# A change to a kernel

A Trainium2 kernel in raw Bass. Each change is traced through the code before it is run; then its result is given, and at the end why.

## The inputs

From the reference program:

~~~python
kernel_name = 'mk_audio_tower_d1_tok_audfeat256_r4_e2315c'
~~~

The reference program's inputs, by name, type and shape:

~~~text
x: float32 [32, 375, 64]
L0_tok_score_proj: float32 [64, 1]
L0_attn_qkv_w: float32 [192, 64]
L0_attn_qkv_b: float32 [192]
L0_attn_proj_w: float32 [64, 64]
L0_attn_proj_b: float32 [64]
L0_attn_logit_scale: float32 [8]
L0_attn_mlp1_w: float32 [96, 2]
L0_attn_mlp1_b: float32 [96]
L0_attn_mlp2_w: float32 [8, 96]
L0_attn_mlp2_b: float32 [8]
L0_ffn_gamma: float32 [64]
L0_ffn_beta: float32 [64]
L0_ffn_Wr: float32 [64, 8]
L0_ffn_br: float32 [8]
L0_ffn_W1: float32 [8, 64, 128]
L0_ffn_b1: float32 [8, 128]
L0_ffn_W2: float32 [8, 128, 64]
L0_ffn_b2: float32 [8, 64]
~~~

## The kernel

This version passes the check below. Parts that the changes do not touch are left out, as marked.

~~~python
import concourse.bass as bass
from concourse import mybir
from contextlib import ExitStack
B, N, C = 32, 375, 64
NSEL = N // 2
H, D = 8, 8
E, HID = 8, 128
META = 96
HALF = (NSEL + 1) // 2
LQ = 2 * HALF
REST = NSEL - HALF
TP, TC = 125, 3
REL = LQ + NSEL - 1
KSCALE = 16.0
WSCALE = 64.0
QW = 32
NCH, CB = 8, 4
CT = 2 * CB
EPS = 1e-5
MAGIC = float(0x5F3759DF)
class Batch:
    def __init__(self, pair, rest):
        self.pair, self.rest = pair, rest
    def __add__(self, d):
        return Batch(self.pair, self.rest + d)
    @property
    def n(self):
        return 2 * self.pair + self.rest
    @property
    def buf(self):
        return self.rest % 2
    @property
    def turn(self):
        return self.pair + self.rest // 2
    def within(self, count):
        return not isinstance(self.pair, int) or 0 <= self.n < count
def passed(eng, sem, value):
    if not isinstance(value, int) or value > 0:
        eng.wait_ge(sem, value)
def held(eng, sem, value, spare):
    passed(eng, sem, value)
    eng.sem_inc(spare, 1)
def audio_tower(nc, x, score_proj, qkv_w, qkv_b, proj_w, proj_b, logit_scale, mlp1_w, mlp1_b,
                mlp2_w, mlp2_b, gamma, beta, Wr, br, W1, b1, W2, b2, rel_log, out):
    f32, f16, i32 = mybir.dt.float32, mybir.dt.float16, mybir.dt.int32
    ALU, ACT, AX = mybir.AluOpType, mybir.ActivationFunctionType, mybir.AxisListType
    bias_dram = nc.dram_tensor("bias_scratch", (3, H, HALF, REL), f16, kind="Internal").ap()
    ctx = ExitStack()
    with ctx:
        def sb(name, shape, dt=f32):
            return ctx.enter_context(nc.sbuf_tensor(name, shape, dt))
        def ps(name, banks):
            return ctx.enter_context(nc.psum_tensor(name, [128, 512 * banks], f32))
        def sem(name):
            return ctx.enter_context(nc.semaphore(name))
        ident = sb("ident", [128, 128])
        ident16 = sb("ident16", [128, 128], f16)
        before = sb("before", [TP, TC, N])
        tiny = sb("tiny", [TP, N])
        place_i = sb("place_i", [TP, LQ], i32)
        place = sb("place", [TP, LQ])
# ... lines 62 to 66 left out
        qk_scale = sb("qk_scale", [HALF, 2, 2, H])
        ls = sb("ls", [HALF, H])
        rel = sb("rel", [2, 2 * REL])
        m1t = sb("m1t", [2, META])
        m1b = sb("m1b", [META, 1])
        m2t = sb("m2t", [META, H])
        m2rep = sb("m2rep", [META, H, 128])
        m2b = sb("m2b", [128, H])
        m2bs = sb("m2bs", [128, H])
        hid = sb("hid", [META, 2 * REL])
        hT = sb("hT", [HID, 2, E, CT * HALF])
        hT_flat = hT[0:HALF, :, :, :].rearrange("p b e n -> p (b e n)")
        dist = hT_flat[:, 0:2 * H * REL].rearrange("p (r h w) -> p r h w", r=2, h=H)
        dist16 = hT_flat[:, 2 * H * REL:2 * H * REL + 3 * H * REL // 2].bitcast(f16).rearrange("p (r h w) -> p r h w", r=3, h=H)
        bias_q = sb("bias_q", [128, 2, H, NSEL], f16)
        bias_k = sb("bias_k", [128, 2, 2, H, LQ], f16)
        X = sb("X", [TP, 2, TC, C + 1])
# ... lines 84 to 90 left out
        stats = sb("stats", [HALF, 2, 6])
        mv = sb("mv", [HALF, 2, 2, 2])
        xn = sb("xn", [HALF, 2, C])
        xnT = sb("xnT", [C + 1, LQ])
        qkv = sb("qkv", [HALF, 2, 2, 3 * C])
        sq = sb("sq", [HALF, 2, 2 * C])
        nv = sb("nv", [HALF, 4 * H + 2])
        ni = sb("ni", [HALF, 4 * H + 2], i32)
        ny = sb("ny", [HALF, 4 * H + 2])
# ... lines 100 to 102 left out
        stack = sb("stack", [HALF, 2, 2, 2, H, QW], f16)
        qT1 = sb("qT1", [128, 2, 2, LQ], f16)
        kT = sb("kT", [128, 2, 2, 4, LQ], f16)
        qT2 = sb("qT2", [128, 2, LQ], f16)
        V = sb("V", [128, 2, 2, H, QW])
        P = sb("P", [128, 4, 4, LQ])
        oT = sb("oT", [128, 2, LQ])
        rz = sb("rz", [HALF, 16])
        on = sb("on", [HALF, 2, C])
        onT = sb("onT", [C + 1, LQ])
        hsel = sb("hsel", [HALF, B, 2, C])
# ... lines 114 to 120 left out
        ones16 = sb("ones16", [1, HALF], f16)
# ... lines 122 to 126 left out
        prio_i = sb("prio_i", [HALF, E], i32)
        prio = sb("prio", [HALF, E])
# ... lines 129 to 155 left out
        s2 = ps("s2", 4)
        MA = ps("MA", 1)
        MB = ps("MB", 1)
        MA16 = MA[:, :].bitcast(f16)
        MC = s2[:, 1024:1536]
# ... lines 161 to 170 left out
        S = {n: sem(n) for n in names}
# ... lines 172 to 180 left out
        spare = sem("spare")
        out_done = [out_done0, out_done1]
        x_v = x.rearrange("b (p c) f -> b p c f", c=TC)
        FIRST, LAST = 2, B - 6
        def steps(eng, step):
            for t in range(-5, FIRST):
                step(Batch(0, t))
            with eng.Fori(FIRST // 2, LAST // 2) as k:
                step(Batch(k, 0))
                step(Batch(k, 1))
            for t in range(LAST, B + 1):
                step(Batch(0, t))
        def chunk_steps(eng, step):
            for c in range(-2, 2):
                step(Batch(0, c))
            with eng.Fori(1, (NCH - 2) // 2) as k:
                step(Batch(k, 0))
                step(Batch(k, 1))
            for c in range(NCH - 2, NCH):
                step(Batch(0, c))
        block = ctx.enter_context(nc.Block())
        @block.sync
        def _(sp):
            def load_x(b):
                passed(sp, gathered, b.n - 1)
                sp.dma_start(X[:, b.buf, :, 0:C], x_v[b.n, :, :, :]).then_inc(x_loaded[b.buf], 16)
            sp.dma_start(wscore[:, :], score_proj.rearrange("f o -> o f").broadcast_to([TP, C])).then_inc(c_wscore, 16)
            load_x(Batch(0, 0))
            load_x(Batch(0, 1))
            for tile in range(2):
                for part in range(2):
                    src = bass.AP(bias_dram.tensor, bias_dram.offset + part * H * HALF * REL + NSEL - 1 - HALF * tile,
                                  [[REL - 1, HALF - tile], [HALF * REL, H], [1, LQ]])
                    if tile == 0 and part == 0:
                        sp.wait_ge(bias_stored, 16)
                    sp.dma_start(bias_k[0:HALF - tile, tile, part, :, :], src).then_inc(bias_loaded, 16)
                src = bass.AP(bias_dram.tensor, bias_dram.offset + 2 * H * HALF * REL + NSEL - HALF * tile,
                              [[REL - 1, HALF], [HALF * REL, H], [1, NSEL]])
                sp.dma_start(bias_q[0:HALF, tile, :, :], src).then_inc(bias_loaded, 16)
            with sp.Fori(1, B // 2) as k:
                load_x(Batch(k, 0))
                load_x(Batch(k, 1))
            def store(c):
                if not c.within(NCH):
                    return
                sp.wait_ge(y_dve, 24 * (c.n + 1))
                for half, rows in ((0, HALF), (1, REST)):
                    dst = out[bass.ds(c.n * CB, CB), half * HALF:half * HALF + rows, :].rearrange("b p f -> p b f")
                    src = yo[0:rows, c.buf, :, :].rearrange("p (b t) f -> p b t f", t=2)[:, :, half, :]
                    sp.dma_start(dst, src).then_inc(out_done[c.buf], 16)
            chunk_steps(sp, store)
            sp.wait_ge(out_done[0], 16 * NCH)
            sp.wait_ge(out_done[1], 16 * NCH)
        @block.gpsimd
        def _(pool):
            nc.gpsimd.memset(ident[:, :], 0.0).then_inc(const_pool, 1)
            nc.gpsimd.memset(tiny[:, :], -1e-37).then_inc(const_pool, 1)
            nc.gpsimd.iota(place_i[:, :], pattern=[[1, LQ]], base=0, channel_multiplier=0).then_inc(const_pool, 1)
            nc.gpsimd.iota(prio_i[:, :], pattern=[[-1, E]], base=E, channel_multiplier=0).then_inc(const_pool, 1)
            pool.wait_ge(const_pool, 4)
            nc.gpsimd.affine_select(out=ident[:, :], in_=ident[:, :], compare_op=ALU.not_equal, fill=1.0,
                                    base=0, pattern=[[-1, 128]], channel_multiplier=1).then_inc(const_pool, 1)
            for c in range(TC):
                nc.gpsimd.affine_select(out=before[:, c, :], in_=tiny[:, :], compare_op=ALU.is_gt, fill=0.0,
                                        base=c, pattern=[[-1, TC], [-3, TP]],
                                        channel_multiplier=TC).then_inc(const_pool, 1)
            def newton(sems, count, base, y, v, t):
                for r in range(3):
                    nc.gpsimd.tensor_tensor(t, y, y, ALU.mult).then_inc(sems, 1)
                    pool.wait_ge(sems, base + 4 * r + 1)
                    nc.gpsimd.tensor_tensor(t, t, v, ALU.mult).then_inc(sems, 1)
                    held(pool, sems, base + 4 * r + 2, spare)
                    nc.gpsimd.tensor_scalar(t, t, -0.5, 1.5, ALU.mult, ALU.add).then_inc(sems, 1)
                    pool.wait_ge(sems, base + 4 * r + 3)
                    nc.gpsimd.tensor_tensor(y, y, t, ALU.mult).then_inc(sems, 1)
                    if r < 2 or count > 12:
                        pool.wait_ge(sems, base + 4 * r + 4)
            def step(t):
                b = t + 1
                if b.within(B):
                    pool.wait_ge(qkv_out, 2 * (b.n + 1))
                    held(pool, pv_done, 4 * (b.n - 1), spare)
                    for tile in range(2):
# ... lines 264 to 272 left out
                if b.within(B):
                    pool.wait_ge(rank_done, TC * (b.n + 1))
                    held(pool, gathered, b.n - 1, spare)
                    for c in range(TC):
                        nc.gpsimd.tensor_scalar(onehot[:, b.buf, c, :], place[:, :], rank[:, b.buf, c:c + 1],
                                                None, ALU.is_equal).then_inc(onehot_done, 1)
                turn = t + 4
                if turn.within(B + 1):
                    pool.wait_ge(norm_steps, 5 * (turn.n + 1))
                    newton(newton_done, 13, 13 * turn.n, ny[:, :], nv[:, :], nt[:, :])
                    passed(pool, stack_dve, 3 * turn.n - 5)
                    nc.gpsimd.tensor_tensor(qk_factor[:, :], ny[:, 0:4 * H],
                                            qk_scale[:, :, :, :].rearrange("p t q h -> p (t q h)"),
                                            ALU.mult).then_inc(newton_done, 1)
            pool.wait_ge(const_dve, CONST_DVE)
            pool.wait_ge(const_act, CONST_ACT)
            steps(pool, step)
            def bc(v):
                return v.rearrange("p (t o) -> p t o", o=1).broadcast_to([HALF, CT, C])
            def rows(v):
                return v.rearrange("p (o f) -> p o f", o=1).broadcast_to([HALF, CT, C])
            def chunk(c):
# ... lines 295 to 299 left out
                for again in range(2):
                    pool.wait_ge(n_stat, 38 * b.n + 19 * (again + 1))
                    newton(n_pool, 13, at + 14 * again, n_y[:, :], n_v[:, :], n_t[:, :])
                    src = h4 if again == 0 else n_x[:, :, :]
# ... lines 304 to 308 left out
                    else:
                        nc.gpsimd.tensor_tensor(n_z[:, :, :], n_z[:, :, :], bc(n_y[:, :]), ALU.mult).then_inc(n_pool, 1)
                        pool.wait_ge(n_pool, at + 28)
                nc.gpsimd.tensor_tensor(n_z[:, :, :], n_z[:, :, :], rows(gam[:, :]), ALU.mult).then_inc(n_pool, 1)
                pool.wait_ge(n_pool, at + 29)
                passed(pool, n_hi, b.n)
                nc.gpsimd.tensor_tensor(n_x[:, :, :], n_z[:, :, :], rows(bet[:, :]), ALU.add).then_inc(n_pool, 1)
                pool.wait_ge(n_pool, at + 30)
                pool.wait_ge(n_hi, b.n + 1)
                nc.gpsimd.tensor_tensor(xs[:, :, C:2 * C], n_x[:, :, :], xs[:, :, 0:C],
                                        ALU.subtract).then_inc(n_pool, 1)
            pool.wait_ge(h_done, B)
            chunk_steps(pool, chunk)
        @block.scalar
        def _(act):
            for half in range(2):
                act.dma_start(w_raw[:, half, :], qkv_w[half * META:(half + 1) * META, :]).then_inc(c_qkvw, 16)
            act.dma_start(w_qkv[C:C + 1, :], qkv_b.rearrange("(o n) -> o n", o=1)).then_inc(c_qkvb, 16)
            act.dma_start(wp_raw[:, :], proj_w).then_inc(c_projw, 16)
            act.dma_start(w_proj[C:C + 1, :], proj_b.rearrange("(o n) -> o n", o=1)).then_inc(c_projb, 16)
            act.dma_start(ls[:, :], logit_scale.rearrange("(o n) -> o n", o=1).broadcast_to([HALF, H])).then_inc(c_ls, 16)
            act.dma_start(rel[:, :], rel_log).then_inc(c_rel, 16)
            act.dma_start(m1t[:, :], mlp1_w.rearrange("m c -> c m"), allow_slow_non_contiguous=True).then_inc(c_mlp, 16)
            act.dma_start(m1b[:, :], mlp1_b.rearrange("(m o) -> m o", o=1)).then_inc(c_mlp, 16)
            act.dma_start(m2t[:, :], mlp2_w.rearrange("h m -> m h"), allow_slow_non_contiguous=True).then_inc(c_mlp, 16)
            act.dma_start(m2b[:, :], mlp2_b.rearrange("(o n) -> o n", o=1).broadcast_to([128, H])).then_inc(c_mlp, 16)
            act.wait_ge(c_mlp, 64)
            for r in range(2):
                act.wait_ge(const_pe, r + 1)
                nc.scalar.activation(hid[:, r * REL:(r + 1) * REL], s1[0:META, 512 * r:512 * r + REL], ACT.Relu,
                                     bias=m1b[:, :]).then_inc(const_act, 1)
            act.wait_ge(const_pe, 5)
            nc.scalar.activation(w_qkv[0:C, 0:META], MA[0:C, 0:META], ACT.Copy).then_inc(const_act, 1)
            nc.scalar.activation(w_qkv[0:C, META:2 * META], MA[0:C, META:2 * META], ACT.Copy).then_inc(const_act, 1)
            nc.scalar.activation(w_proj[0:C, :], MA[0:C, 192:192 + C], ACT.Copy).then_inc(const_act, 1)
            act.wait_ge(const_dve, 1)
            for half in range(2):
                nc.scalar.activation(qk_scale[:, half, 0, :], ls[:, :], ACT.Exp).then_inc(const_act, 1)
            act.wait_ge(const_dve, 2)
            for n in range(2 * H):
                r, h = n // H, n % H
                act.wait_ge(const_pe, 6 + n)
                nc.scalar.activation(dist[:, r, h, :], s2[0:HALF, 512 * (n % 4):512 * (n % 4) + REL], ACT.Identity,
                                     bias=m2bs[0:HALF, h:h + 1], scale=KSCALE).then_inc(const_act, 1)
            act.dma_start(w1raw[0:C, :, :], W1.rearrange("e d h -> d e h")).then_inc(c_moe, 16)
            act.dma_start(w1raw[C:2 * C, :, :], W1.rearrange("e d h -> d e h")).then_inc(c_moe, 16)
            act.dma_start(wr_raw[0:C, :], Wr).then_inc(c_moe, 16)
            act.dma_start(wr_raw[C:2 * C, :], Wr).then_inc(c_moe, 16)
            act.dma_start(w2[:, :, :], W2.rearrange("e h d -> h e d")).then_inc(c_moe, 16)
            act.dma_start(b1raw[:, :], b1).then_inc(c_moe, 16)
            act.dma_start(b2raw[:, :], b2.rearrange("(o e) d -> o (e d)", o=1)).then_inc(c_moe, 16)
            act.dma_start(br_b[:, :], br.rearrange("(o n) -> o n", o=1).broadcast_to([HALF, E])).then_inc(c_moe, 16)
            act.dma_start(gam[:, :], gamma.rearrange("(o n) -> o n", o=1).broadcast_to([HALF, C])).then_inc(c_moe, 16)
            act.dma_start(bet[:, :], beta.rearrange("(o n) -> o n", o=1).broadcast_to([HALF, C])).then_inc(c_moe, 16)
            act.wait_ge(const_dve, 5)
            act.dma_start(bias_dram.rearrange("r h p w -> p (r h) w"),
                          dist16.rearrange("p r h w -> p (r h) w")).then_inc(bias_stored, 16)
            def exps(b, pair):
                if not b.within(B):
                    return
                rows = HALF - pair % 2
                passed(act, pv_done, 4 * (b.n - 1) + pair + 1)
                for k in range(2):
                    act.wait_ge(s2_ready, 8 * b.n + 2 * pair + k + 1)
                    nc.scalar.activation(P[0:rows, pair, 2 * k:2 * k + 2, :].rearrange("p j l -> p (j l)"),
                                         s2[0:rows, 512 * k:512 * k + 2 * LQ], ACT.Exp,
                                         scale=1.0 / KSCALE).then_inc(exp_done, 1)
            def step(t):
                b = t + (-1)
# ... lines 378 to 468 left out
            chunk_steps(act, chunk)
        @block.vector
        def _(dve):
            nc.vector.memset(bias_q[64:128, :, :, :], 0.0)
            nc.vector.memset(bias_k[64:128, :, :, :, :], 0.0)
            dve.wait_ge(c_ls, 16)
            nc.vector.tensor_scalar(ls[:, :], ls[:, :], LOG100, None, ALU.min).then_inc(const_dve, 1)
            dve.wait_ge(c_mlp, 64)
            nc.vector.tensor_scalar(m2bs[:, :], m2b[:, :], KSCALE, None, ALU.mult)
            nc.vector.tensor_copy(m2rep[:, :, :], m2t[:, :].rearrange("p (h o) -> p h o", o=1)
                                  .broadcast_to([META, H, 128])).then_inc(const_dve, 1)
            dve.wait_ge(const_act, 7 + 2 * H)
            nc.vector.tensor_copy(dist16[:, 0, :, :], dist[:, 0, :, :]).then_inc(const_dve, 1)
            nc.vector.tensor_copy(dist16[:, 2, :, :], dist[:, 1, :, :]).then_inc(const_dve, 1)
            dve.wait_ge(const_dve, 3)
            nc.vector.tensor_tensor(dist16[:, 1, :, :], dist[:, 0, :, :], dist16[:, 0, :, :],
                                    ALU.subtract).then_inc(const_dve, 1)
            dve.wait_ge(const_pool, 8)
            nc.vector.tensor_copy(ident16[:, :], ident[:, :])
            nc.vector.tensor_copy(place[:, :], place_i[:, :])
            nc.vector.tensor_copy(prio[:, :], prio_i[:, :])
            nc.vector.memset(qk_scale[:, :, 1, :], KSCALE)
            nc.vector.memset(xnT[C:C + 1, :], 1.0)
            nc.vector.memset(onT[C:C + 1, :], 1.0)
            nc.vector.memset(ones16[:, :], 1.0)
            nc.vector.memset(kT[:, :, :, :, :], 0.0)
            nc.vector.memset(V[:, :, :, :, :], 0.0)
            nc.vector.memset(P[:, :, :, :], 0.0)
            nc.vector.memset(nv[:, :], 1.0)
            nc.vector.memset(sq[:, :, :], 1.0)
            nc.vector.memset(stack[:, :, :, :, :, :], 0.0).then_inc(const_dve, 1)
            dve.wait_ge(const_dve, 6)
            nc.vector.memset(stack[:, :, :, 1, :, 24:25].rearrange("p b t h o -> p (b t) (h o)"), 1.0)
            nc.vector.memset(V[0:HALF, :, :, :, D:D + 1].rearrange("p b t h o -> p (b t) (h o)"), 1.0).then_inc(const_dve, 1)
            def split_max(b, n):
                if not b.within(B):
                    return
                half, j = n // 4, n % 4
                dve.wait_ge(s1_ready, 8 * b.n + n + 1)
                nc.vector.tensor_reduce(stack[:, b.buf, half, 0, 2 * j:2 * j + 2, 24:25],
                                        s1[0:HALF, 512 * (n % 2):512 * (n % 2) + 2 * NSEL].rearrange("p (h m) -> p h m", h=2),
                                        AX.X, ALU.max, negate=True).then_inc(neg_max, 1)
            def step(t):
                squares = sq[:, :, :].rearrange("p t (g d) -> p (t g) d", d=D)
# ... lines 513 to 549 left out
                if gated.within(B):
# ... lines 551 to 553 left out
                    dve.wait_ge(gate_steps, k + 1)
                    nc.vector.reciprocal(gate[:, :], egate[:, :]).then_inc(gate_steps, 1)
                    dve.wait_ge(gate_steps, k + 2)
                    hb = hsel[:, bass.ds(b.n, 1), :, :].rearrange("p o t f -> p (o t) f")
                    nc.vector.tensor_tensor(hb, sel[:, :, 0:C],
                                            gate[:, :].rearrange("p (t o) -> p t o", o=1).broadcast_to([HALF, 2, C]),
                                            ALU.mult).then_inc(gate_steps, 1)
                if scored.within(B):
                    b = scored
# ... lines 563 to 566 left out
                        nc.vector.scalar_tensor_tensor(flags[:, c, :], MA[0:TP, 0:N], X[:, b.buf, c, C:C + 1],
                                                       before[:, c, :], ALU.subtract, ALU.is_gt,
                                                       accum_out=rank[:, b.buf, c:c + 1]).then_inc(rank_done, 1)
                if (t + 4).within(B + 1):
                    b, p = t + 4, 5 * (t + 4).n
                    passed(dve, qkv_out, 2 * b.n)
                    passed(dve, newton_done, 13 * b.n)
                    nc.vector.tensor_reduce(nv[:, 0:4 * H].rearrange("p (g o) -> p g o", o=1), squares, AX.X,
                                            ALU.add).then_inc(norm_steps, 1)
                if gated.within(B):
                    b, k = gated, 7 * gated.n
                    held(dve, gate_steps, k + 3, spare)
                    for half in range(2):
                        nc.vector.bn_stats(stats[:, half, :], hsel[:, bass.ds(b.n, 1), half, :].rearrange("p o f -> p (o f)")
                                           ).then_inc(gate_steps, 1)
                if (t + 4).within(B + 1):
                    dve.wait_ge(norm_steps, p + 1)
                    nc.vector.tensor_scalar(nv[:, 0:4 * H], nv[:, 0:4 * H], 1e-24, None, ALU.max).then_inc(norm_steps, 1)
                if gated.within(B):
                    held(dve, gate_steps, k + 5, spare)
                    for half in range(2):
                        nc.vector.bn_aggr(mv[:, gated.buf, half, :], stats[:, half, :]).then_inc(gate_steps, 1)
                if (t + 4).within(B + 1):
                    b = t + 4
                    passed(dve, gate_steps, 7 * (b.n + 1) if b.within(B) else 7 * B)
                    nc.vector.tensor_scalar(nv[:, 4 * H:4 * H + 2], mv[:, b.buf, :, 1], EPS, None,
                                            ALU.add).then_inc(norm_steps, 1)
                if last.within(B):
                    dve.wait_ge(pr_ready, last.n + 1)
                    hb = hsel[:, bass.ds(last.n, 1), :, :].rearrange("p o t f -> p (o t f)")
                    nc.vector.tensor_tensor(hb, hb, MB[0:HALF, 0:2 * C], ALU.add).then_inc(h_done, 1)
                if (t + 4).within(B + 1):
                    dve.wait_ge(norm_steps, p + 3)
                    nc.vector.tensor_scalar(ni[:, :], nv[:, :].bitcast(i32), 1, None,
                                            ALU.logical_shift_right).then_inc(norm_steps, 1)
                split_max(t + 1, 0)
                if (t + 4).within(B + 1):
                    dve.wait_ge(norm_steps, p + 4)
                    nc.vector.tensor_scalar(ny[:, :].bitcast(i32), ni[:, :], -1.0, MAGIC, ALU.mult,
                                            ALU.add).then_inc(norm_steps, 1)
                split_max(t + 1, 1)
                if normed.within(B):
                    b = normed
                    dve.wait_ge(stack_hi, 3 * b.n + 1)
                    for qk, at in ((0, 2 * D), (1, D)):
                        nc.vector.tensor_tensor(stack[:, b.buf, :, qk, :, at:at + D],
                                                qn[:, :, qk * C:(qk + 1) * C].rearrange("p t (h d) -> p t h d", d=D),
                                                stack[:, b.buf, :, qk, :, 0:D], ALU.subtract).then_inc(stack_dve, 1)
                split_max(t + 1, 2)
                split_max(t + 1, 3)
                split_max(t + 1, 4)
                split_max(t + 1, 5)
# ... lines 619 to 623 left out
            nc.vector.tensor_scalar(w1raw[:, :, :], w1raw[:, :, :], WSCALE, None, ALU.mult)
            nc.vector.tensor_scalar(wr_raw[:, :], wr_raw[:, :], WSCALE, None, ALU.mult).then_inc(const_dve, 1)
            dve.wait_ge(const_dve, CONST_DVE + 1)
            nc.vector.tensor_copy(w1s[:, :, 0, :], w1raw[:, :, :])
            nc.vector.tensor_copy(wrs[:, 0, :], wr_raw[:, :])
            nc.vector.tensor_copy(b2hl[:, 0, :], b2raw[:, :]).then_inc(const_dve, 1)
            dve.wait_ge(const_dve, CONST_DVE + 2)
            nc.vector.tensor_tensor(w1s[:, :, 1, :], w1raw[:, :, :], w1s[:, :, 0, :], ALU.subtract)
            nc.vector.tensor_tensor(wrs[:, 1, :], wr_raw[:, :], wrs[:, 0, :], ALU.subtract)
# ... lines 633 to 668 left out
            def b8(v):
                return v.rearrange("p (t o) -> p t o", o=1).broadcast_to([HALF, CT, E])
            def over_e(v):
                return v.rearrange("p (o e) -> p o e", o=1).broadcast_to([HALF, CT, E])
# ... lines 673 to 721 left out
        def _(pe):
            mm = nc.tensor.matmul
            pe.wait_ge(c_rel, 16)
            pe.wait_ge(c_mlp, 64)
            for r in range(2):
                mm(s1[0:META, 512 * r:512 * r + REL], m1t[:, :], rel[:, r * REL:(r + 1) * REL], start=True,
                   stop=True).then_inc(const_pe, 1)
            pe.wait_ge(const_pool, 5)
            pe.wait_ge(c_qkvw, 32)
            pe.wait_ge(c_projw, 16)
            for r in range(2):
                nc.tensor.transpose(MA[0:C, r * META:(r + 1) * META], w_raw[:, r, :], ident[0:META, 0:META]).then_inc(const_pe, 1)
            nc.tensor.transpose(MA[0:C, 192:192 + C], wp_raw[:, :], ident[0:C, 0:C]).then_inc(const_pe, 1)
            pe.wait_ge(const_act, 2)
            pe.wait_ge(const_dve, 2)
            for n in range(2 * H):
                r, h = n // H, n % H
                if n >= 4:
                    pe.wait_ge(const_act, 7 + n - 3)
                mm(s2[:, 512 * (n % 4):512 * (n % 4) + REL], m2rep[:, h, :], hid[:, r * REL:(r + 1) * REL], start=True,
                   stop=True).then_inc(const_pe, 1)
            def row_max(b, n):
                if not b.within(B):
                    return
                half, j = n // 4, n % 4
                g, hh = j // 2, 2 * (j % 2)
                if n < 2:
                    pe.wait_ge(t1_out, 5 * b.n + 3 + 2 * n)
                passed(pe, neg_max, 8 * b.n + n - 1)
                o = s1[0:HALF, 512 * (n % 2):512 * (n % 2) + 2 * NSEL]
                mm(o, ident16[:, 0:HALF], bias_q[:, half, 2 * j:2 * j + 2, :].rearrange("p h m -> p (h m)"),
                   start=True, stop=False)
                mm(o.rearrange("p (h m) -> p h m", h=2), qT1[:, b.buf, g, half * HALF:(half + 1) * HALF],
                   kT[:, b.buf, g, hh:hh + 2, 0:NSEL], start=False, stop=True).then_inc(s1_ready, 1)
            def logits(b, u):
                if not b.within(B):
                    return
                g, tile, k = u // 4, u // 2 % 2, u % 2
                rows = HALF - tile
                if u == 0:
                    pe.wait_ge(t2_out, b.n + 1)
                passed(pe, exp_done, 8 * b.n + u - 1)
                at, h0 = 512 * k, 4 * g + 2 * k
                for part in range(2):
                    mm(s2[0:rows, at:at + 2 * LQ], ident16[:, 0:rows],
                       bias_k[:, tile, part, h0:h0 + 2, :].rearrange("p h l -> p (h l)"),
                       start=part == 0, stop=part == 1)
                for j in range(2):
                    last = mm(s2[0:rows, at + j * LQ:at + (j + 1) * LQ],
                              kT[:, b.buf, g, 2 * k + j, tile * HALF:tile * HALF + rows], qT2[:, g, :],
                              start=False, stop=True, skip_group_check=True)
                last.then_inc(s2_ready, 1)
            def weigh(b, u):
                if not b.within(B):
                    return
                g, tile = u // 2, u % 2
                pe.wait_ge(exp_done, 8 * b.n + 2 * u + 2)
                if u == 0:
                    pe.wait_ge(v_done, 2 * (b.n + 1))
                    passed(pe, h_done, b.n)
                for hh in range(4):
                    last = mm(MB[32 * hh:32 * hh + QW, g * LQ:(g + 1) * LQ], V[:, b.buf, tile, 4 * g + hh, :],
                              P[:, u, hh, :], start=tile == 0, stop=tile == 1, tile_position=(0, 32 * hh),
                              skip_group_check=True)
                last.then_inc(pv_done, 1)
            def step(t):
# ... lines 788 to 849 left out
                if b.within(B):
                    pe.wait_ge(onT_out, b.n + 1)
                    for half in range(2):
                        last = mm(MB[0:HALF, half * C:(half + 1) * C], onT[:, half * HALF:(half + 1) * HALF], w_proj[:, :],
                                  start=True, stop=True)
                    last.then_inc(pr_ready, 1)
                logits(t, 4)
                logits(t, 5)
                logits(t, 6)
                logits(t, 7)
                row_max(t + 1, 0)
                row_max(t + 1, 1)
                weigh(t, 0)
                row_max(t + 1, 2)
                b = t + 2
                if b.within(B):
                    pe.wait_ge(stack_dve, 3 * (b.n + 1))
# ... lines 867 to 873 left out
                                                           stack[:, b.buf, half, qk, 4 * g:4 * g + 4, :].rearrange("p h w -> p (h w)"),
                                                           ident16[0:HALF, 0:HALF])
                    last.then_inc(t1_ready, 1)
                row_max(t + 1, 3)
                weigh(t, 1)
                row_max(t + 1, 4)
                row_max(t + 1, 5)
                weigh(t, 2)
                row_max(t + 1, 6)
                row_max(t + 1, 7)
                weigh(t, 3)
            pe.wait_ge(const_act, CONST_ACT)
            pe.wait_ge(const_dve, CONST_DVE)
            pe.wait_ge(c_qkvb, 16)
            pe.wait_ge(c_projb, 16)
            pe.wait_ge(bias_loaded, 16 * 6)
            steps(pe, step)
            pe.wait_ge(c_moe, 160)
            pe.wait_ge(h_done, B)
            nc.tensor.transpose(MB[:, 0:E], b1raw[:, :], ident[0:E, 0:E]).then_inc(const_pe, 1)
            pe.wait_ge(const_dve, CONST_DVE + 3)
            def first(c, e):
                if not c.within(NCH):
                    return
                if e == 0:
                    pe.wait_ge(xsT_out, c.n + 1)
                passed(pe, gelu_done, E * c.n + e - 1)
                for k in range(2):
                    at = 1024 * (e % 2) + 512 * k
                    for part in range(2):
                        last = mm(s2[:, at:at + 376], w1s[:, e, part, :], xsT[:, c.buf, 376 * k:376 * (k + 1)],
                                  start=part == 0, stop=part == 1)
                last.then_inc(h_ready, 1)
# ... lines 907 to 935 left out
                    last.then_inc(lg_ready, 1)
            chunk_steps(pe, chunk)
LOG100 = 4.605170185988092
CONST_DVE = 7
CONST_ACT = 7 + 2 * H
_INS = ["x", "L0_tok_score_proj", "L0_attn_qkv_w", "L0_attn_qkv_b", "L0_attn_proj_w", "L0_attn_proj_b",
        "L0_attn_logit_scale", "L0_attn_mlp1_w", "L0_attn_mlp1_b", "L0_attn_mlp2_w", "L0_attn_mlp2_b",
        "L0_ffn_gamma", "L0_ffn_beta", "L0_ffn_Wr", "L0_ffn_br", "L0_ffn_W1", "L0_ffn_b1", "L0_ffn_W2",
        "L0_ffn_b2"]
def kernel(**inputs):
# ... lines 946 to 950 left out
    rel_log = np.stack([np.zeros(2 * REL, np.float32), np.concatenate([r, r[::-1]])])
    nc = bacc.Bacc("TRN2", target_bir_lowering=False, num_devices=1)
    arrays, args = {}, []
    for name in _INS:
        a = np.ascontiguousarray(inputs[name])
        arrays[f"in_{name}_dram"] = a
        args.append(nc.dram_tensor(f"in_{name}_dram", a.shape, mybir.dt.from_np(a.dtype), kind="ExternalInput").ap())
    arrays["rel_log_dram"] = rel_log
    args.append(nc.dram_tensor("rel_log_dram", rel_log.shape, mybir.dt.float32, kind="ExternalInput").ap())
    args.append(nc.dram_tensor("out_dram", (B, NSEL, C), mybir.dt.float32, kind="ExternalOutput").ap())
# ... lines 961 to 964 left out
~~~

## The check

Each version is built for the chip and then run in the instruction-level simulator with its race detector on. The run must end, and the outputs must be finite and agree with the reference within bounds. A version can fail by a data race, a semaphore race, a deadlock, NaN or inf, wrong values, a read of memory that it has not written, or a refusal by the build. The simulator fills memory that was never written with NaN and refuses most reads of bytes that still belong to an earlier tile.

## Change 1, to the kernel above

~~~diff
--- before.py
+++ after.py
@@ -76,8 +76,8 @@
         hid = sb("hid", [META, 2 * REL])
         hT = sb("hT", [HID, 2, E, CT * HALF])
         hT_flat = hT[0:HALF, :, :, :].rearrange("p b e n -> p (b e n)")
-        dist = hT_flat[:, 0:2 * H * REL].rearrange("p (r h w) -> p r h w", r=2, h=H)
-        dist16 = hT_flat[:, 2 * H * REL:2 * H * REL + 3 * H * REL // 2].bitcast(f16).rearrange("p (r h w) -> p r h w", r=3, h=H)
+        dist = hT_flat[:, 0:H * REL].rearrange("p (h w) -> p h w", h=H)
+        dist16 = hT_flat[:, H * REL:H * REL + 3 * H * REL // 2].bitcast(f16).rearrange("p (r h w) -> p r h w", r=3, h=H)
         bias_q = sb("bias_q", [128, 2, H, NSEL], f16)
         bias_k = sb("bias_k", [128, 2, 2, H, LQ], f16)
         X = sb("X", [TP, 2, TC, C + 1])
@@ -212,6 +212,7 @@
                     src = bass.AP(bias_dram.tensor, bias_dram.offset + part * H * HALF * REL + NSEL - 1 - HALF * tile,
                                   [[REL - 1, HALF - tile], [HALF * REL, H], [1, LQ]])
                     if tile == 0 and part == 0:
+                        sp.wait_ge(const_pool, 11)
                         sp.wait_ge(bias_stored, 16)
                     sp.dma_start(bias_k[0:HALF - tile, tile, part, :, :], src).then_inc(bias_loaded, 16)
                 src = bass.AP(bias_dram.tensor, bias_dram.offset + 2 * H * HALF * REL + NSEL - HALF * tile,
@@ -244,6 +245,9 @@
                 nc.gpsimd.affine_select(out=before[:, c, :], in_=tiny[:, :], compare_op=ALU.is_gt, fill=0.0,
                                         base=c, pattern=[[-1, TC], [-3, TP]],
                                         channel_multiplier=TC).then_inc(const_pool, 1)
+            for n, pad in enumerate((bias_q[64:128, :, :, :], bias_k[64:128, :, :, :, :], P[64:128, :, :, :])):
+                pool.wait_ge(const_pool, 8 + n)
+                nc.gpsimd.memset(pad, 0.0).then_inc(const_pool, 1)
             def newton(sems, count, base, y, v, t):
                 for r in range(3):
                     nc.gpsimd.tensor_tensor(t, y, y, ALU.mult).then_inc(sems, 1)
@@ -284,8 +288,9 @@
                     nc.gpsimd.tensor_tensor(qk_factor[:, :], ny[:, 0:4 * H],
                                             qk_scale[:, :, :, :].rearrange("p t q h -> p (t q h)"),
                                             ALU.mult).then_inc(newton_done, 1)
-            pool.wait_ge(const_dve, CONST_DVE)
-            pool.wait_ge(const_act, CONST_ACT)
+            pool.wait_ge(const_pool, 11)
+            pool.wait_ge(const_dve, 4)
+            pool.wait_ge(const_act, 7)
             steps(pool, step)
             def bc(v):
                 return v.rearrange("p (t o) -> p t o", o=1).broadcast_to([HALF, CT, C])
@@ -321,17 +326,17 @@
             chunk_steps(pool, chunk)
         @block.scalar
         def _(act):
+            act.dma_start(rel[:, :], rel_log).then_inc(c_rel, 16)
+            act.dma_start(m1t[:, :], mlp1_w.rearrange("m c -> c m"), allow_slow_non_contiguous=True).then_inc(c_mlp, 16)
+            act.dma_start(m1b[:, :], mlp1_b.rearrange("(m o) -> m o", o=1)).then_inc(c_mlp, 16)
+            act.dma_start(m2t[:, :], mlp2_w.rearrange("h m -> m h"), allow_slow_non_contiguous=True).then_inc(c_mlp, 16)
+            act.dma_start(m2b[:, :], mlp2_b.rearrange("(o n) -> o n", o=1).broadcast_to([128, H])).then_inc(c_mlp, 16)
             for half in range(2):
                 act.dma_start(w_raw[:, half, :], qkv_w[half * META:(half + 1) * META, :]).then_inc(c_qkvw, 16)
             act.dma_start(w_qkv[C:C + 1, :], qkv_b.rearrange("(o n) -> o n", o=1)).then_inc(c_qkvb, 16)
             act.dma_start(wp_raw[:, :], proj_w).then_inc(c_projw, 16)
             act.dma_start(w_proj[C:C + 1, :], proj_b.rearrange("(o n) -> o n", o=1)).then_inc(c_projb, 16)
             act.dma_start(ls[:, :], logit_scale.rearrange("(o n) -> o n", o=1).broadcast_to([HALF, H])).then_inc(c_ls, 16)
-            act.dma_start(rel[:, :], rel_log).then_inc(c_rel, 16)
-            act.dma_start(m1t[:, :], mlp1_w.rearrange("m c -> c m"), allow_slow_non_contiguous=True).then_inc(c_mlp, 16)
-            act.dma_start(m1b[:, :], mlp1_b.rearrange("(m o) -> m o", o=1)).then_inc(c_mlp, 16)
-            act.dma_start(m2t[:, :], mlp2_w.rearrange("h m -> m h"), allow_slow_non_contiguous=True).then_inc(c_mlp, 16)
-            act.dma_start(m2b[:, :], mlp2_b.rearrange("(o n) -> o n", o=1).broadcast_to([128, H])).then_inc(c_mlp, 16)
             act.wait_ge(c_mlp, 64)
             for r in range(2):
                 act.wait_ge(const_pe, r + 1)
@@ -341,15 +346,19 @@
             nc.scalar.activation(w_qkv[0:C, 0:META], MA[0:C, 0:META], ACT.Copy).then_inc(const_act, 1)
             nc.scalar.activation(w_qkv[0:C, META:2 * META], MA[0:C, META:2 * META], ACT.Copy).then_inc(const_act, 1)
             nc.scalar.activation(w_proj[0:C, :], MA[0:C, 192:192 + C], ACT.Copy).then_inc(const_act, 1)
-            act.wait_ge(const_dve, 1)
+            act.wait_ge(const_dve, 3)
             for half in range(2):
                 nc.scalar.activation(qk_scale[:, half, 0, :], ls[:, :], ACT.Exp).then_inc(const_act, 1)
-            act.wait_ge(const_dve, 2)
+            act.wait_ge(const_dve, 4)
             for n in range(2 * H):
                 r, h = n // H, n % H
                 act.wait_ge(const_pe, 6 + n)
-                nc.scalar.activation(dist[:, r, h, :], s2[0:HALF, 512 * (n % 4):512 * (n % 4) + REL], ACT.Identity,
+                nc.scalar.activation(dist[:, h, :] if r == 0 else dist16[:, 2, h, :], s2[0:HALF, 512 * (n % 4):512 * (n % 4) + REL], ACT.Identity,
                                      bias=m2bs[0:HALF, h:h + 1], scale=KSCALE).then_inc(const_act, 1)
+            act.wait_ge(const_dve, CONST_DVE)
+            act.wait_ge(const_act, CONST_ACT)
+            act.dma_start(bias_dram.rearrange("r h p w -> p (r h) w"),
+                          dist16.rearrange("p r h w -> p (r h) w")).then_inc(bias_stored, 16)
             act.dma_start(w1raw[0:C, :, :], W1.rearrange("e d h -> d e h")).then_inc(c_moe, 16)
             act.dma_start(w1raw[C:2 * C, :, :], W1.rearrange("e d h -> d e h")).then_inc(c_moe, 16)
             act.dma_start(wr_raw[0:C, :], Wr).then_inc(c_moe, 16)
@@ -360,13 +369,12 @@
             act.dma_start(br_b[:, :], br.rearrange("(o n) -> o n", o=1).broadcast_to([HALF, E])).then_inc(c_moe, 16)
             act.dma_start(gam[:, :], gamma.rearrange("(o n) -> o n", o=1).broadcast_to([HALF, C])).then_inc(c_moe, 16)
             act.dma_start(bet[:, :], beta.rearrange("(o n) -> o n", o=1).broadcast_to([HALF, C])).then_inc(c_moe, 16)
-            act.wait_ge(const_dve, 5)
-            act.dma_start(bias_dram.rearrange("r h p w -> p (r h) w"),
-                          dist16.rearrange("p r h w -> p (r h) w")).then_inc(bias_stored, 16)
             def exps(b, pair):
                 if not b.within(B):
                     return
                 rows = HALF - pair % 2
+                if isinstance(b.pair, int) and b.n == 0 and pair == 0:
+                    act.wait_ge(const_pool, 11)
                 passed(act, pv_done, 4 * (b.n - 1) + pair + 1)
                 for k in range(2):
                     act.wait_ge(s2_ready, 8 * b.n + 2 * pair + k + 1)
@@ -469,37 +477,34 @@
             chunk_steps(act, chunk)
         @block.vector
         def _(dve):
-            nc.vector.memset(bias_q[64:128, :, :, :], 0.0)
-            nc.vector.memset(bias_k[64:128, :, :, :, :], 0.0)
+            nc.vector.memset(qk_scale[:, :, 1, :], KSCALE)
+            nc.vector.memset(xnT[C:C + 1, :], 1.0)
+            nc.vector.memset(onT[C:C + 1, :], 1.0)
+            nc.vector.memset(ones16[:, :], 1.0)
+            nc.vector.memset(nv[:, :], 1.0)
+            nc.vector.memset(sq[:, :, :], 1.0)
+            nc.vector.memset(kT[:, :, :, :, :], 0.0)
+            nc.vector.memset(V[:, :, :, :, :], 0.0)
+            nc.vector.memset(stack[:, :, :, :, :, :], 0.0).then_inc(const_dve, 1)
+            dve.wait_ge(const_pool, 8)
+            nc.vector.tensor_copy(ident16[:, :], ident[:, :])
+            nc.vector.tensor_copy(place[:, :], place_i[:, :])
+            nc.vector.tensor_copy(prio[:, :], prio_i[:, :])
+            dve.wait_ge(const_dve, 1)
+            nc.vector.memset(stack[:, :, :, 1, :, 24:25].rearrange("p b t h o -> p (b t) (h o)"), 1.0)
+            nc.vector.memset(V[0:HALF, :, :, :, D:D + 1].rearrange("p b t h o -> p (b t) (h o)"), 1.0).then_inc(const_dve, 1)
             dve.wait_ge(c_ls, 16)
             nc.vector.tensor_scalar(ls[:, :], ls[:, :], LOG100, None, ALU.min).then_inc(const_dve, 1)
             dve.wait_ge(c_mlp, 64)
             nc.vector.tensor_scalar(m2bs[:, :], m2b[:, :], KSCALE, None, ALU.mult)
             nc.vector.tensor_copy(m2rep[:, :, :], m2t[:, :].rearrange("p (h o) -> p h o", o=1)
                                   .broadcast_to([META, H, 128])).then_inc(const_dve, 1)
-            dve.wait_ge(const_act, 7 + 2 * H)
-            nc.vector.tensor_copy(dist16[:, 0, :, :], dist[:, 0, :, :]).then_inc(const_dve, 1)
-            nc.vector.tensor_copy(dist16[:, 2, :, :], dist[:, 1, :, :]).then_inc(const_dve, 1)
-            dve.wait_ge(const_dve, 3)
-            nc.vector.tensor_tensor(dist16[:, 1, :, :], dist[:, 0, :, :], dist16[:, 0, :, :],
-                                    ALU.subtract).then_inc(const_dve, 1)
-            dve.wait_ge(const_pool, 8)
-            nc.vector.tensor_copy(ident16[:, :], ident[:, :])
-            nc.vector.tensor_copy(place[:, :], place_i[:, :])
-            nc.vector.tensor_copy(prio[:, :], prio_i[:, :])
-            nc.vector.memset(qk_scale[:, :, 1, :], KSCALE)
-            nc.vector.memset(xnT[C:C + 1, :], 1.0)
-            nc.vector.memset(onT[C:C + 1, :], 1.0)
-            nc.vector.memset(ones16[:, :], 1.0)
-            nc.vector.memset(kT[:, :, :, :, :], 0.0)
-            nc.vector.memset(V[:, :, :, :, :], 0.0)
-            nc.vector.memset(P[:, :, :, :], 0.0)
-            nc.vector.memset(nv[:, :], 1.0)
-            nc.vector.memset(sq[:, :, :], 1.0)
-            nc.vector.memset(stack[:, :, :, :, :, :], 0.0).then_inc(const_dve, 1)
-            dve.wait_ge(const_dve, 6)
-            nc.vector.memset(stack[:, :, :, 1, :, 24:25].rearrange("p b t h o -> p (b t) (h o)"), 1.0)
-            nc.vector.memset(V[0:HALF, :, :, :, D:D + 1].rearrange("p b t h o -> p (b t) (h o)"), 1.0).then_inc(const_dve, 1)
+            for h in range(H):
+                dve.wait_ge(const_act, 8 + h)
+                nc.vector.tensor_copy(dist16[:, 0, h, :], dist[:, h, :]).then_inc(const_dve, 1)
+                dve.wait_ge(const_dve, 5 + 2 * h)
+                nc.vector.tensor_tensor(dist16[:, 1, h, :], dist[:, h, :], dist16[:, 0, h, :],
+                                        ALU.subtract).then_inc(const_dve, 1)
             def split_max(b, n):
                 if not b.within(B):
                     return
@@ -567,44 +572,41 @@
                         nc.vector.scalar_tensor_tensor(flags[:, c, :], MA[0:TP, 0:N], X[:, b.buf, c, C:C + 1],
                                                        before[:, c, :], ALU.subtract, ALU.is_gt,
                                                        accum_out=rank[:, b.buf, c:c + 1]).then_inc(rank_done, 1)
+                if gated.within(B):
+                    b, k = gated, 7 * gated.n
+                    held(dve, gate_steps, k + 3, spare)
+                    for half in range(2):
+                        nc.vector.bn_stats(stats[:, half, :], hsel[:, bass.ds(b.n, 1), half, :].rearrange("p o f -> p (o f)")
+                                           ).then_inc(gate_steps, 1)
+                if last.within(B):
+                    dve.wait_ge(pr_ready, last.n + 1)
+                    hb = hsel[:, bass.ds(last.n, 1), :, :].rearrange("p o t f -> p (o t f)")
+                    nc.vector.tensor_tensor(hb, hb, MB[0:HALF, 0:2 * C], ALU.add).then_inc(h_done, 1)
+                split_max(t + 1, 0)
+                if gated.within(B):
+                    held(dve, gate_steps, k + 5, spare)
+                    for half in range(2):
+                        nc.vector.bn_aggr(mv[:, gated.buf, half, :], stats[:, half, :]).then_inc(gate_steps, 1)
+                split_max(t + 1, 1)
                 if (t + 4).within(B + 1):
                     b, p = t + 4, 5 * (t + 4).n
                     passed(dve, qkv_out, 2 * b.n)
                     passed(dve, newton_done, 13 * b.n)
                     nc.vector.tensor_reduce(nv[:, 0:4 * H].rearrange("p (g o) -> p g o", o=1), squares, AX.X,
                                             ALU.add).then_inc(norm_steps, 1)
-                if gated.within(B):
-                    b, k = gated, 7 * gated.n
-                    held(dve, gate_steps, k + 3, spare)
-                    for half in range(2):
-                        nc.vector.bn_stats(stats[:, half, :], hsel[:, bass.ds(b.n, 1), half, :].rearrange("p o f -> p (o f)")
-                                           ).then_inc(gate_steps, 1)
-                if (t + 4).within(B + 1):
-                    dve.wait_ge(norm_steps, p + 1)
-                    nc.vector.tensor_scalar(nv[:, 0:4 * H], nv[:, 0:4 * H], 1e-24, None, ALU.max).then_inc(norm_steps, 1)
-                if gated.within(B):
-                    held(dve, gate_steps, k + 5, spare)
-                    for half in range(2):
-                        nc.vector.bn_aggr(mv[:, gated.buf, half, :], stats[:, half, :]).then_inc(gate_steps, 1)
                 if (t + 4).within(B + 1):
                     b = t + 4
                     passed(dve, gate_steps, 7 * (b.n + 1) if b.within(B) else 7 * B)
                     nc.vector.tensor_scalar(nv[:, 4 * H:4 * H + 2], mv[:, b.buf, :, 1], EPS, None,
                                             ALU.add).then_inc(norm_steps, 1)
-                if last.within(B):
-                    dve.wait_ge(pr_ready, last.n + 1)
-                    hb = hsel[:, bass.ds(last.n, 1), :, :].rearrange("p o t f -> p (o t f)")
-                    nc.vector.tensor_tensor(hb, hb, MB[0:HALF, 0:2 * C], ALU.add).then_inc(h_done, 1)
+                if (t + 4).within(B + 1):
+                    dve.wait_ge(norm_steps, p + 1)
+                    nc.vector.tensor_scalar(nv[:, 0:4 * H], nv[:, 0:4 * H], 1e-24, None, ALU.max).then_inc(norm_steps, 1)
+                split_max(t + 1, 2)
                 if (t + 4).within(B + 1):
                     dve.wait_ge(norm_steps, p + 3)
                     nc.vector.tensor_scalar(ni[:, :], nv[:, :].bitcast(i32), 1, None,
                                             ALU.logical_shift_right).then_inc(norm_steps, 1)
-                split_max(t + 1, 0)
-                if (t + 4).within(B + 1):
-                    dve.wait_ge(norm_steps, p + 4)
-                    nc.vector.tensor_scalar(ny[:, :].bitcast(i32), ni[:, :], -1.0, MAGIC, ALU.mult,
-                                            ALU.add).then_inc(norm_steps, 1)
-                split_max(t + 1, 1)
                 if normed.within(B):
                     b = normed
                     dve.wait_ge(stack_hi, 3 * b.n + 1)
@@ -612,7 +614,10 @@
                         nc.vector.tensor_tensor(stack[:, b.buf, :, qk, :, at:at + D],
                                                 qn[:, :, qk * C:(qk + 1) * C].rearrange("p t (h d) -> p t h d", d=D),
                                                 stack[:, b.buf, :, qk, :, 0:D], ALU.subtract).then_inc(stack_dve, 1)
-                split_max(t + 1, 2)
+                if (t + 4).within(B + 1):
+                    dve.wait_ge(norm_steps, p + 4)
+                    nc.vector.tensor_scalar(ny[:, :].bitcast(i32), ni[:, :], -1.0, MAGIC, ALU.mult,
+                                            ALU.add).then_inc(norm_steps, 1)
                 split_max(t + 1, 3)
                 split_max(t + 1, 4)
                 split_max(t + 1, 5)
@@ -733,7 +738,7 @@
                 nc.tensor.transpose(MA[0:C, r * META:(r + 1) * META], w_raw[:, r, :], ident[0:META, 0:META]).then_inc(const_pe, 1)
             nc.tensor.transpose(MA[0:C, 192:192 + C], wp_raw[:, :], ident[0:C, 0:C]).then_inc(const_pe, 1)
             pe.wait_ge(const_act, 2)
-            pe.wait_ge(const_dve, 2)
+            pe.wait_ge(const_dve, 4)
             for n in range(2 * H):
                 r, h = n // H, n % H
                 if n >= 4:
@@ -747,6 +752,8 @@
                 g, hh = j // 2, 2 * (j % 2)
                 if n < 2:
                     pe.wait_ge(t1_out, 5 * b.n + 3 + 2 * n)
+                if isinstance(b.pair, int) and b.n == 0 and n == 0:
+                    pe.wait_ge(bias_loaded, 16 * 6)
                 passed(pe, neg_max, 8 * b.n + n - 1)
                 o = s1[0:HALF, 512 * (n % 2):512 * (n % 2) + 2 * NSEL]
                 mm(o, ident16[:, 0:HALF], bias_q[:, half, 2 * j:2 * j + 2, :].rearrange("p h m -> p (h m)"),
@@ -853,14 +860,15 @@
                         last = mm(MB[0:HALF, half * C:(half + 1) * C], onT[:, half * HALF:(half + 1) * HALF], w_proj[:, :],
                                   start=True, stop=True)
                     last.then_inc(pr_ready, 1)
+                row_max(t + 1, 0)
                 logits(t, 4)
+                row_max(t + 1, 1)
                 logits(t, 5)
+                row_max(t + 1, 2)
                 logits(t, 6)
+                row_max(t + 1, 3)
                 logits(t, 7)
-                row_max(t + 1, 0)
-                row_max(t + 1, 1)
-                weigh(t, 0)
-                row_max(t + 1, 2)
+                row_max(t + 1, 4)
                 b = t + 2
                 if b.within(B):
                     pe.wait_ge(stack_dve, 3 * (b.n + 1))
@@ -874,19 +882,17 @@
                                                            stack[:, b.buf, half, qk, 4 * g:4 * g + 4, :].rearrange("p h w -> p (h w)"),
                                                            ident16[0:HALF, 0:HALF])
                     last.then_inc(t1_ready, 1)
-                row_max(t + 1, 3)
+                weigh(t, 0)
+                row_max(t + 1, 5)
                 weigh(t, 1)
-                row_max(t + 1, 4)
-                row_max(t + 1, 5)
+                row_max(t + 1, 6)
                 weigh(t, 2)
-                row_max(t + 1, 6)
                 row_max(t + 1, 7)
                 weigh(t, 3)
             pe.wait_ge(const_act, CONST_ACT)
             pe.wait_ge(const_dve, CONST_DVE)
             pe.wait_ge(c_qkvb, 16)
             pe.wait_ge(c_projb, 16)
-            pe.wait_ge(bias_loaded, 16 * 6)
             steps(pe, step)
             pe.wait_ge(c_moe, 160)
             pe.wait_ge(h_done, B)
@@ -936,7 +942,7 @@
                     last.then_inc(lg_ready, 1)
             chunk_steps(pe, chunk)
 LOG100 = 4.605170185988092
-CONST_DVE = 7
+CONST_DVE = 4 + 2 * H
 CONST_ACT = 7 + 2 * H
 _INS = ["x", "L0_tok_score_proj", "L0_attn_qkv_w", "L0_attn_qkv_b", "L0_attn_proj_w", "L0_attn_proj_b",
         "L0_attn_logit_scale", "L0_attn_mlp1_w", "L0_attn_mlp1_b", "L0_attn_mlp2_w", "L0_attn_mlp2_b",
~~~

### Trace

1. Hunks in order.
- `dist` shrinks to one [H, REL] plane, and `dist16` starts at H*REL inside `hT_flat`.
- SP waits `const_pool` 11 before the first bias load.
- Pool gains three memsets: `bias_q`, `bias_k` and `P`, all on 64:128.
- Pool enters `steps` on `const_pool` 11, `const_dve` 4, `const_act` 7.
- ACT constant DMAs are reordered. Its waits become `const_dve` 3 and 4, r=1 goes straight to `dist16[:, 2]`, and the bias store moves ahead of the MoE loads behind CONST_DVE and CONST_ACT.
- `exps` gains a `const_pool` 11 wait for batch 0.
- DVE setup is reordered, with a per-head split of dist, and the full `P` memset is gone.
- The DVE step moves `bn_stats`, `h_done`, `bn_aggr`, the norm steps and `split_max`.
- PE waits `const_dve` 4, and the `bias_loaded` wait moves into `row_max`. `row_max`, `logits`, t1 transposes and `weigh` are interleaved anew. CONST_DVE becomes 4+2H.

2. Sizes. NSEL=187, HALF=94, LQ=188, REL=374. `dist` takes 8*374=2992 fp32. `dist16` starts at 2992 and takes 3*2992/2=4488 words, which is 8976 f16 = 3*8*374. The end is 7480 of 2*8*8*94=12032. In bounds and disjoint.

3. `const_pool`. Four setup instructions give 4, `ident` select 5, three `before` selects 8. The new memsets wait 8, 9, 10 and give 9, 10, 11. All waiters of 11 are met, and Pool waits on no other engine here. The targets are SBUF, so GpSimd may write them.

4. Does anything read rows of `P` that nobody fills now? `weigh` reads `P[:, u, hh, :]` on 128 partitions. `exps` writes 0:94 for even pairs and 0:93 for odd ones, all four j. Memset covers 64:128, so row 93 of odd pairs and rows 94:128 are zero. Rows 0:64 come from exp before `pe.wait_ge(exp_done, 8 * b.n + 2 * u + 2)`. The overlap on 64:94 is ordered by `act.wait_ge(const_pool, 11)`. Batch 0 is reached with an integer pair (t=-5..1 are unrolled), so the guard is emitted. In the loop k is a register and the `isinstance` test short-circuits.

5. `bias_q` and `bias_k`. DMA fills rows 0:94 (0:93 for `bias_k` tile 1), with zeros above from Pool. The overlap at 64:94 is ordered by SP's `const_pool` 11 before the first load, and the later loads follow it in SP's program. PE reads after `bias_loaded` 96. The first visible reader is `row_max(0,0)` at t=-1, where the guard `b.n == 0 and n == 0` holds. `logits` of batch 0 belongs to t=0, later in PE order. Six loads of 16 give 96. The final wait is for the full sum, so partial increments cannot fool it.

6. `const_dve`. `stack` memset 1, ones 2, `ls` 3, `m2rep` 4. Then head h gives 5+2h and 6+2h, ending at 20 = 4+16 = CONST_DVE. DVE waits 5+2h after the copy of head h: h=0 gives 5, h=3 gives 11, h=7 gives 19. Each matches, so the read of `dist16[:, 0, h]` has its own wait, which the Trainium skill requires even on one VectorE queue. The wait for 1 precedes the ones written over `stack` and `V`, and both memsets are at or before that increment.

7. `const_act`. Relu 2, weight copies 5, exps 7, heads 8..23. DVE waits 8+h, met by n=h with r=0. Planes r=1 go to `dist16[:, 2]`, which DVE never touches. PE waits for n≥4 on 7+n-3, which is 8 at n=4; the order is unchanged. The bias store waits 20 and 23, so all three planes are complete. The f16 conversion of plane 2 happens once, as the copy did.

8. Is there a setup cycle? PE needs `const_dve` 4 for `m2rep`. DVE needs `const_pool` 8, `c_ls` and `c_mlp` for that, none of which depends on PE. ACT needs `const_dve` 3 before its exps and PE `const_act` 2 before heads. Closed: DVE waits for ACT only from 8 onward, after 4 is given. `c_mlp` still gets four 16s.

9. Pool starts earlier. `qk_scale` slot 0 is complete at `const_act` 7 and slot 1 at `const_dve` 1. `place` is before 2, and `nv` before 1. Its step reads of qkv and rank are behind `qkv_out`, `rank_done` and `norm_steps`, so dropping CONST_ACT exposes none of the printed operands.

10. Norm counting. Old: reduce, max, eps, shift, ny. New: reduce p+1, eps p+2, max p+3, shift p+4, ny p+5. Max waits p+1, covering reduce. Shift waits p+3, which now means reduce, eps and max. Ny waits p+4. Eps writes columns 32:34 and max 0:32, so their swap is harmless. Pool still waits 5(n+1). Eps waits `gate_steps` 7(n+1), and `bn_aggr` comes before it in the same step. `k` is assigned in the `bn_stats` block and survives; `p` is assigned before all its uses.

11. DVE against PE, step t=10. PE: row_max(11,0), logits 4, row_max 1, logits 5, row_max 2, logits 6, row_max 3, logits 7, row_max 4, transposes for 12. row_max 4 needs `neg_max` 8*11+3=91, that is splits 0,1,2. DVE does splits 0,1,2 before the `normed` block, so PE is not held by work behind `stack_dve`. The transposes wait 3*13=39. DVE reaches its two stack subtractions after split 2, whose `s1_ready` 91 comes from row_max 2, earlier in PE. Split 3 comes after `normed` and needs row_max 3, also before the transposes. row_max 5 needs split 3, after `normed`; no cycle.

12. Does `h_done` close? DVE waits `pr_ready`, issued by PE before row_max(11,0). weigh(10,0) needs `h_done` 10, given before split 0. It now follows row_max 4, all of whose splits lie after `h_done`. Closed.

13. `logits` now depend on DVE: row_max(11,2) needs split 0, and logits 6 follows it. Split 0 follows the gate block, which needs an ACT result. logits(10,4) also follows row_max(11,0), which needs `t1_out` 5*11+3=58 from a copy of transposes issued in step 9. Could ACT place these after exps(10,2) or exps(10,3)? The ACT step is left out, so this is not decided. exps(10,2) itself needs `s2_ready` 85 and `pv_done` 39, the latter from step 9's weighs. No printed line closes a loop.

14. Ends. At t=-1 logits and weigh are absent and row_max(0,n) runs: n=0 needs `neg_max` -1 and n=1 needs 0, both skipped; n=2 needs 1, from split 0. At t=31 row_max and split are absent and logits and weigh run. At t=28, `(t+4)` is 32, gated is out of range and eps waits 7*32=224, the final count.

15. PSUM. `s1` halves alternate, with each rewrite behind `neg_max` n-1. `s2` banks alternate behind `exp_done` u-1. Interleaving the two tensors shares no bank. `MB` is rewritten by weigh only after `h_done`, which follows DVE's read. The t1 destination is left out.

16. Weighing: setup counts, padding coverage and norm counts all close. The riskiest new access is exp into `P` over Pool's zeroed rows, closed by `act.wait_ge(const_pool, 11)`. The remaining danger is a cycle through the unprinted ACT order, from row_max now preceding logits. The printed lines give none, so the forecast is a pass, with deadlock as the main alternative.

Verdict before the run: it passes the check (chance of passing: 77 in 100).

### Result

The version passed the check.

## Why change 1 passed

A near version failed with a data race:

~~~text
RaceCondition: Serialization hazard (Pool instruction with Q7 core 0 writing SBUF partitions 64-79 then Pool instruction with Q7 core 4 writing SBUF partitions 64-79): the earlier instruction is Pool instruction #16 and engine Pool is only synchronized with Pool instructions through #15 when the current instruction issues; two Q7 cores both reading, or both writing, the same 16 SBUF partitions at the same time can corrupt data and hang the Pool engine (seen on trn2 hardware). Make the Pool engine wait for the earlier instruction's completion before it issues the current one.
Earlier instruction:
[cut]
~~~

From that version to this one:

~~~diff
--- before.py
+++ after.py
@@ -289,6 +289,7 @@
                                             qk_scale[:, :, :, :].rearrange("p t q h -> p (t q h)"),
                                             ALU.mult).then_inc(newton_done, 1)
-            pool.wait_ge(const_dve, CONST_DVE)
-            pool.wait_ge(const_act, CONST_ACT)
+            pool.wait_ge(const_pool, 11)
+            pool.wait_ge(const_dve, 4)
+            pool.wait_ge(const_act, 7)
             steps(pool, step)
             def bc(v):
~~~

The fragile place is Pool's entry into `steps`. The last setup memset, likely on `P[64:128, :, :, :]`, starts at partition 64, so Q7 core 0 writes 64-79. The next Pool compute instruction is likely the first `onehot` `tensor_scalar` of batch 0, whose block stands before the `newton` call in `step`. It presumably starts at partition 0 with 125 rows, as its input `place` does, so core 4 writes 64-79; the declaration of `onehot` and its batch offset are left out.

The message supplies the rule: two cores must not both write the same 16 partitions at once, so Pool must wait for the earlier completion. The Trainium skill adds that consecutive Pool instructions are no barrier between cores.

The near version entered `steps` on `CONST_DVE` and `CONST_ACT`. Neither count includes the third memset: DVE waits only for `const_pool` 8, and ACT takes its `const_pool` 11 wait in `exps`. The message matches: Pool was synchronized through #15, not #16. The passing version has `pool.wait_ge(const_pool, 11)`, the full count of 4+1+3+3. Inside setup, `pool.wait_ge(const_pool, 8 + n)` orders each memset after the Pool instruction before it. The reduced waits, `const_dve` 4 and `const_act` 7, still cover `place`, `nv`, `ident16` and `qk_scale`.

The trace in hindsight. The forecast was right, but no step named the deciding risk. Step 3 counted `const_pool` to 11 and step 9 checked Pool's operands. Neither asked whether the start-64 memset and the next start-0 instruction put two Q7 cores on one 16-partition block. Step 16 ranked exp into `P` as riskiest, yet the near version's run failed at Pool's own entry.

No printed number is false. Steps 10 and 14 rest on the left-out definition of `gated`. Step 13 left the ACT order open; the pass settles that doubt for this simulated run, and nothing about a chip.

To carry over. When Pool instructions on operands starting at another partition are added before existing Pool work, recount which Q7 core touches each 16-partition block and find Pool's own wait on the last one's completion, or an explicit drain of Pool behind it.
